# A change to a kernel

A Trainium2 kernel in Tile. Each change is traced through the code before it is run; then its result is given, and at the end why.

## The inputs

From the reference program:

~~~python
kernel_name = 'mk_cond_resid_d2_seqx_r2_b4e9fa'
~~~

The reference program's inputs, by name, type and shape:

~~~text
x: float32 [8, 512, 512]
cond_256: float32 [8, 128]
mask_SxS_bk1: bool [512, 512]
L0_cond_Wq: float32 [512, 512]
L0_cond_Wk: float32 [512, 512]
L0_cond_Wv: float32 [512, 512]
L0_cond_Wo: float32 [512, 512]
L0_cond_rms_scale: float32 [512]
L0_cond_Wc: float32 [1024, 128]
L0_cond_bc: float32 [1024]
L1_cond_q_right: float32 [4, 128]
L1_cond_spectral_gate: float32 [1, 1, 1, 128]
~~~

## The kernel

This version passes the check below.

~~~python
from contextlib import ExitStack
import concourse.bass as bass
import concourse.tile as tile
from concourse import mybir
from concourse._compat import with_exitstack
F32 = mybir.dt.float32
FR = mybir.dt.float32r
I32 = mybir.dt.int32
U8 = mybir.dt.uint8
AF = mybir.ActivationFunctionType
ALU = mybir.AluOpType
AX = mybir.AxisListType
PSUM = bass.MemoryType.PSUM
DRAM = bass.MemoryType.DRAM
B, S, E, P = 8, 512, 512, 128
H, D = 16, 32
NC = E // P
KL = 128
K0 = S - KL
SCALE = D ** -0.5
NEG = -1.0e30
def f32(ap):
    return ap.bitcast(F32)
def small_constants(nc, new, sb, ps, params, wb, mod, nm):
    cond, rms, wc, bc, qr, gate = params
    condT = sb.tile([P, B], F32, name="condT")
    nc.sync.dma_start(condT, cond)
    wcT = new("qh", "wcT", F32, (P, 2 * E))
    nc.sync.dma_start(wcT, wc)
    bcT = sb.tile([P, 8], F32, name="bcT")
    nc.sync.dma_start(bcT, bc)
    rmsT = sb.tile([P, NC], F32, name="rmsT")
    nc.sync.dma_start(rmsT, rms)
    qrT = sb.tile([P, 4], F32, name="qrT")
    nc.sync.dma_start(qrT, qr)
    gateT = sb.tile([P, 1], F32, name="gateT")
    nc.sync.dma_start(gateT, gate)
    sl = sb.tile([P, B], F32, name="sl")
    nc.scalar.activation(sl, condT, AF.Exp, scale=-1.0)
    nc.vector.tensor_scalar_add(sl, sl, 1.0)
    nc.vector.reciprocal(sl, sl)
    nc.vector.tensor_mul(sl, sl, condT)
    pm = ps.tile([P, 8, B], F32, name="pm", tag="pp")
    for j in range(8):
        nc.tensor.matmul(pm[:, j, :], wcT[:, j * P:(j + 1) * P], sl, start=True, stop=True)
    nc.vector.tensor_tensor(mod, pm, bcT.unsqueeze(2).to_broadcast([P, 8, B]), ALU.add)
    nc.vector.tensor_scalar(wb, mod[:, 4:8, :], -1.0, -1.0, ALU.mult, ALU.add)
    nc.vector.tensor_tensor(wb, wb, rmsT.unsqueeze(2).to_broadcast([P, NC, B]), ALU.mult)
    sq = sb.tile([P, B], F32, name="sqq")
    nn = sb.tile([P, 2], F32, name="nn")
    nc.vector.tensor_mul(sq, condT, condT)
    nc.vector.tensor_reduce(nn[:, 0:1], sq, AX.X, ALU.add)
    sq2 = sb.tile([P, 4], F32, name="sq2")
    nc.vector.tensor_mul(sq2, qrT, qrT)
    nc.vector.tensor_reduce(nn[:, 1:2], sq2, AX.X, ALU.add)
    nc.vector.tensor_scalar_add(nn, nn, 1.0e-8)
    rn = sb.tile([P, 2], F32, name="rn")
    tn = sb.tile([P, 2], F32, name="tn")
    nc.scalar.activation(rn, nn, AF.Ln)
    nc.scalar.activation(rn, rn, AF.Exp, scale=-0.5)
    for _ in range(2):
        nc.vector.tensor_mul(tn, rn, rn)
        nc.vector.tensor_mul(tn, tn, nn)
        nc.vector.tensor_scalar(tn, tn, -0.5, 1.5, ALU.mult, ALU.add)
        nc.vector.tensor_mul(rn, rn, tn)
    ql = sb.tile([P, 2, 4], F32, name="ql4")
    qq = sb.tile([P, 2, 4], F32, name="qr4")
    nc.vector.tensor_scalar(ql[:, 0, :], condT[:, 0:4], rn[:, 0:1], None, ALU.mult)
    nc.vector.tensor_scalar(ql[:, 1, :], ql[:, 0, :], -1.0, None, ALU.mult)
    nc.vector.tensor_scalar(qq[:, 0, :], qrT, rn[:, 1:2], None, ALU.mult)
    nc.vector.tensor_scalar(qq[:, 0, :], qq[:, 0, :], gateT, None, ALU.mult)
    nc.vector.tensor_scalar(qq[:, 1, :], qq[:, 0, :], -1.0, None, ALU.mult)
    left = [[(0, 0), (1, 1), (2, 1), (3, 1)], [(1, 0), (0, 0), (3, 1), (2, 0)],
            [(2, 0), (3, 0), (0, 0), (1, 1)], [(3, 0), (2, 1), (1, 0), (0, 0)]]
    right = [[(0, 0), (1, 0), (2, 0), (3, 0)], [(1, 1), (0, 0), (3, 1), (2, 0)],
             [(2, 1), (3, 0), (0, 0), (1, 1)], [(3, 1), (2, 1), (1, 0), (0, 0)]]
    lm = sb.tile([P, 4, 4], F32, name="lm")
    rm = sb.tile([P, 4, 4], F32, name="rm")
    for i in range(4):
        for j in range(4):
            c, s = left[i][j]
            nc.vector.tensor_copy(lm[:, i, j:j + 1], ql[:, s, c:c + 1])
            c, s = right[i][j]
            nc.vector.tensor_copy(rm[:, i, j:j + 1], qq[:, s, c:c + 1])
    tm = sb.tile([P, 4, 4], F32, name="tm")
    for k in range(4):
        dst = nm if k == 0 else tm
        nc.vector.tensor_tensor(dst, lm[:, :, k:k + 1].to_broadcast([P, 4, 4]),
                                rm[:, k:k + 1, :].to_broadcast([P, 4, 4]), ALU.mult)
        if k:
            nc.vector.tensor_add(nm, nm, tm)
    for i in range(4):
        nc.vector.tensor_scalar_add(nm[:, i, i:i + 1], nm[:, i, i:i + 1], 1.0)
@with_exitstack
def tile_kernel(ctx, tc, xT, xk, cond, mask, wq, wk, wv, wo, rms, wc, bc, qr, gate, cst, hot, yT):
    nc = tc.nc
    nc.scalar.preload_act_table_set("natural_log_exp_and_others")
    cs = ctx.enter_context(tc.tile_pool(name="cs", bufs=1))
    fi = cs.tile([1, 1], I32, name="fi")
    consts = cs.tile([P, 2 * P + 1], F32, name="consts")
    nc.sync.dma_start(consts, cst)
    ident, iota = consts[:, 0:P], consts[:, P:2 * P + 1]
    ones = cs.tile([P, P], F32, name="ones")
    nc.vector.memset(ones, 1.0)
    eps = cs.tile([P, 1], F32, name="eps")
    nc.vector.memset(eps, 1.0e-6)
    wb = cs.tile([P, NC, B], F32, name="wb")
    mod = cs.tile([P, 8, B], F32, name="mod")
    nm = cs.tile([P, 4, 4], F32, name="nm")
    shared = (ident, ones, eps, wb, mod, nm)
    params = (cond, rms, wc, bc, qr, gate)
    narrow_path(tc, xT, xk, mask, wq, wk, wv, wo, iota, hot, params, yT, shared, fi)
    wide = nc.values_load(fi[0:1, 0:1], min_val=0, max_val=1 << 26)
    with tc.If(wide > 0):
        wide_path(tc, xT, mask, wq, wk, wv, wo, yT, shared)
def read_mask(nc, new, sb, ps, mask, iota, ident, ones, fi, sel, deadb):
    m0 = new("mt", "m0", U8)
    mc = sb.tile([P, 1], U8, name="mc")
    nc.sync.dma_start(m0[:, K0:S], mask[0:1, K0:S].to_broadcast([P, KL]))
    nc.sync.dma_start(mc, mask[0:1, K0:S].rearrange("o t -> t o"))
    m0f = new("nw2", "m0f")
    nc.vector.tensor_copy(deadb, m0[:, K0:S])
    livec = sb.tile([P, 1], F32, name="livec")
    nc.vector.tensor_copy(livec, mc)
    fl = sb.tile([P, 4], F32, name="fl")
    nc.vector.tensor_reduce(fl[:, 2:3], deadb, AX.X, ALU.min)
    nc.vector.tensor_scalar(deadb, deadb, fl[:, 2:3], None, ALU.subtract)
    nc.vector.tensor_scalar(livec, livec, fl[:, 2:3], -1.0, ALU.subtract, ALU.mult)
    nc.vector.tensor_scalar(livec, livec, 1.0, None, ALU.add)
    lv = new("nw", "lv", F32, (P, KL))
    nc.vector.tensor_scalar(lv, deadb, -1.0, 1.0, ALU.mult, ALU.add)
    nc.vector.tensor_mul(lv, lv, iota[:, 0:P])
    nc.vector.tensor_reduce(fl[:, 3:4], lv, AX.X, ALU.max)
    oh = sb.tile([P, 1], F32, name="oh")
    nc.vector.tensor_mul(oh, livec, iota[:, P:P + 1])
    nc.vector.tensor_tensor(oh, oh, fl[:, 3:4], ALU.is_equal)
    nc.vector.tensor_scalar(sel, ident, livec, None, ALU.mult)
    nc.vector.scalar_tensor_tensor(sel, deadb, oh, sel, ALU.mult, ALU.add)
    def flag():
        mk = new("nw2", "mk", U8, (P, NC, S))
        nc.sync.dma_start(mk, mask.rearrange("(c p) t -> p c t", p=P))
        nc.sync.dma_start(m0[:, 0:K0], mask[0:1, 0:K0].to_broadcast([P, K0]))
        nc.vector.tensor_copy(m0f[:, 0:K0], m0[:, 0:K0])
        nc.vector.tensor_reduce(fl[:, 1:2], m0f[:, 0:K0], AX.X, ALU.add)
        nc.vector.tensor_scalar(fl[:, 2:3], fl[:, 2:3], float(K0), None, ALU.add)
        nc.vector.tensor_tensor(fl[:, 2:3], fl[:, 2:3], fl[:, 1:2], ALU.subtract)
        for c in range(NC):
            df = new("nw", f"df{c}")
            nc.vector.tensor_tensor(df, mk[:, c, :], m0, ALU.not_equal)
            nc.vector.tensor_reduce(fl[:, 0:1], df, AX.X, ALU.add)
            nc.vector.tensor_add(fl[:, 2:3], fl[:, 2:3], fl[:, 0:1])
        pf = ps.tile([1, 1], F32, name="pf", tag="pp")
        nc.tensor.matmul(pf, fl[:, 2:3], ones[:, 0:1], start=True, stop=True)
        nc.vector.tensor_copy(fi, pf)
    return flag
def finish_rstd(nc, ps, ssq, v, r, ones, eps, eng):
    pss = ps.tile([P, S], F32, name="pss", tag="pp")
    nc.tensor.matmul(pss, ones, ssq, start=True, stop=True)
    nc.scalar.activation(v, pss, AF.Identity, bias=eps, scale=1.0 / E)
    nc.scalar.activation(r, v, AF.Ln)
    nc.scalar.activation(r, r, AF.Exp, scale=-0.5)
    eng.tensor_tensor(v, v, r, ALU.mult)
    eng.tensor_tensor(v, v, r, ALU.mult)
    eng.tensor_scalar(v, v, -0.5, 1.5, ALU.mult, ALU.add)
    eng.tensor_tensor(r, r, v, ALU.mult)
def finish_x1(nc, o, r, x, b, c, wb, mod):
    nc.vector.tensor_tensor(o, o, r, ALU.mult)
    nc.scalar.activation(o, o, AF.Identity, bias=mod[:, c, b:b + 1], scale=wb[:, c, b:b + 1])
    nc.gpsimd.tensor_tensor(o, o, x, ALU.add)
def finish_y(nc, y, x1, b, i, nm, yT):
    nc.scalar.activation(y, x1[0], AF.Copy, scale=nm[:, i, 0:1])
    for j in range(1, NC):
        nc.vector.scalar_tensor_tensor(y, x1[j], nm[:, i, j:j + 1], y, ALU.mult, ALU.add)
    nc.sync.dma_start(yT[b, :, i, :], y)
def narrow_path(tc, xT, xk, mask, wq, wk, wv, wo, iota, hot, params, yT, shared, fi):
    nc = tc.nc
    ident, ones, eps, wb, mod, nm = shared
    with ExitStack() as ctx:
        keep = ctx.enter_context(tc.tile_pool(name="keep", bufs=1))
        sb = ctx.enter_context(tc.tile_pool(name="sb", bufs=1))
        dr = ctx.enter_context(tc.tile_pool(name="dr", bufs=1, space=DRAM))
        ps = ctx.enter_context(tc.tile_pool(name="ps", bufs=2, space=PSUM))
        BUFS = {"raw": 2, "a": 12, "wq": 16, "qh": 2, "ql": 1, "xh": 6, "xl": 6, "o": 8, "p": 6, "y": 2,
                "nw": 2, "nw2": 2, "v": 2, "xres": 1, "mt": 1, "mx": 2, "ss": 1, "rstd": 1}
        def new(tag, name, dt=F32, shape=(P, S)):
            return sb.tile(list(shape), dt, name=name, tag=tag, bufs=BUFS[tag])
        qst = [keep.tile([P, 4, 2, S], FR, name=f"qst{i}") for i in range(2)]
        kst = [keep.tile([P, 4, 2, KL], FR, name=f"kst{i}") for i in range(2)]
        kbd = [keep.tile([P, 2, 4, KL], FR, name=f"kbd{i}") for i in range(2)]
        sel = keep.tile([P, P], F32, name="sel")
        deadb = keep.tile([P, KL], F32, name="deadb")
        kd = [dr.tile([B, 2, P, 2, KL], F32, name=f"kd{i}") for i in range(2)]
        vd = dr.tile([B, P, E], F32, name="vd")
        split = {}
        flag = read_mask(nc, new, keep, ps, mask, iota, ident, ones, fi, sel, deadb)
        def load_split(key, w, tag, engs):
            split[key] = ([], [])
            for c in range(NC):
                if c % 2 == 0:
                    raw = new("raw", f"raw_{key}{c}", F32, (P, 2, E))
                    nc.sync.dma_start(raw, w[:, c:c + 2, :])
                h = new(tag, f"{key}h{c}", FR)
                l = new(tag, f"{key}l{c}", FR)
                nc.scalar.copy(h, raw[:, c % 2, :])
                engs[c % len(engs)].tensor_tensor(l, raw[:, c % 2, :], f32(h), ALU.subtract)
                split[key][0].append(h)
                split[key][1].append(l)
        GB = 4
        xr = {}
        xks = {}
        def load_xk(g):
            for i in range(GB):
                xr[g, i] = new("o", f"xr{g}{i}")
                nc.sync.dma_start(xr[g, i], xk[g * GB + i])
        def gather(g):
            for e in range(NC):
                h = new("xh", f"xkh{g}{e}", FR, (P, GB, KL))
                l = new("xl", f"xkl{g}{e}", FR, (P, GB, KL))
                pg = ps.tile([P, GB, KL], F32, name=f"pg{g}{e}", tag="pp")
                for i in range(GB):
                    nc.tensor.matmul(pg[:, i, :], xr[g, i][:, e * P:(e + 1) * P], sel, start=True, stop=True)
                nc.scalar.copy(h, pg)
                nc.vector.tensor_tensor(l, pg, f32(h), ALU.subtract)
                xks[g, e] = (h, l)
        def passes(key, x, e):
            (h, l), (xh, xl) = (split[key][0][e], split[key][1][e]), x
            return (h, xh), (l, xh), (h, xl)
        def key_chunk(g, c):
            if True:
                pk = ps.tile([P, GB, KL], F32, name=f"pk{g}{c}", tag="pm" if c % 2 else "ps")
                for e in range(NC):
                    for n, (w, x) in enumerate(passes("k", xks[g, e], e)):
                        nc.tensor.matmul(pk, w[:, c * P:(c + 1) * P], x,
                                         start=(e == 0 and n == 0), stop=(e == NC - 1 and n == 2))
                kh = new("p", f"kh{g}{c}", FR, (P, GB, KL))
                kl = new("p", f"kl{g}{c}", FR, (P, GB, KL))
                nc.scalar.copy(kh, pk)
                nc.vector.tensor_tensor(kl, pk, f32(kh), ALU.subtract)
                for n, t in enumerate((kh, kl)):
                    nc.sync.dma_start(kd[n][g * GB:(g + 1) * GB, c // 2, :, c % 2, :].rearrange("b p t -> p b t"), f32(t))
        def value_part(g, i):
            if True:
                pv = ps.tile([P, E], F32, name=f"pv{g}{i}", tag="pp")
                for e in range(NC):
                    for n, (w, x) in enumerate(passes("v", xks[g, e], e)):
                        nc.tensor.matmul(pv, x[:, i, :], w,
                                         start=(e == 0 and n == 0), stop=(e == NC - 1 and n == 2))
                vs = new("y", f"vs{g}{i}")
                nc.scalar.copy(vs, pv)
                nc.sync.dma_start(vd[g * GB + i], vs)
        load_xk(0)
        load_split("k", wk, "a", [nc.gpsimd, nc.vector])
        gather(0)
        for c in range(NC):
            key_chunk(0, c)
        load_split("v", wv, "wq", [nc.gpsimd, nc.vector])
        for i in range(GB):
            value_part(0, i)
        load_xk(1)
        hotf = new("qh", "hotf", F32, (8, 8 * KL))
        hotr = new("qh", "hotr", FR, (8, 8 * KL))
        biasr = new("rstd", "biasr", FR, (1, KL))
        nc.sync.dma_start(hotf, hot)
        nc.scalar.copy(hotr, hotf)
        nc.scalar.activation(biasr, deadb[0:1, :], AF.Copy, scale=NEG)
        for i in range(2):
            nc.gpsimd.memset(f32(kbd[i]), 0.0)
            nc.sync.dma_start(f32(qst[i][104:105]).rearrange("p h c (k t) -> p (h c k) t", t=P),
                              ones[0:1, :].unsqueeze(1).to_broadcast([1, 8 * NC, P]))
            nc.sync.dma_start(f32(kst[i][96:104]).rearrange("p h c k -> p (h c k)"), f32(hotr))
            nc.sync.dma_start(f32(kst[i][104:105]).rearrange("p h c k -> p (h c) k"),
                              f32(biasr).unsqueeze(1).to_broadcast([1, 8, KL]))
        gather(1)
        load_split("q", wq, "wq", [nc.gpsimd, nc.vector])
        NS = B * NC
        x_split, q_pair, q_max, p_of, v_of, a_of, o_of, ssum, x_res, rs = {}, {}, {}, {}, {}, {}, {}, {}, {}, {}
        po_of = {}
        def split_x(b, e0):
            raw = new("raw", f"xraw{b}_{e0}", F32, (P, 2, S))
            nc.sync.dma_start(raw, xT[b, :, e0:e0 + 2, :])
            for e in (e0, e0 + 1):
                early = b == 0 and e0
                h = new("a" if early else "xh", f"xh{b}_{e}", FR)
                l = new("a" if early else "xl", f"xl{b}_{e}", FR)
                nc.scalar.copy(h, raw[:, e - e0, :])
                nc.gpsimd.tensor_tensor(l, raw[:, e - e0, :], f32(h), ALU.subtract)
                x_split[b, e] = (h, l)
        def load_keys(p):
            b, i = p // 2, p % 2
            for n, src in enumerate((0, 0, 1)):
                nc.sync.dma_start(f32(kst[i][32 * n:32 * n + 32]).rearrange("d h c t -> d h (c t)"),
                                  kd[src][b, i].rearrange("(h d) c t -> d h (c t)", d=D))
        def load_diagonals(p):
            b, i = p // 2, p % 2
            for h in range(4):
                nc.sync.dma_start(f32(kbd[i][32 * h:32 * h + 32, :, h, :]), kd[0][b, i, 32 * h:32 * h + 32])
        def load_values(b):
            v_of[b] = new("v", f"v{b}")
            nc.sync.dma_start(v_of[b], vd[b])
        def q_ops(g):
            b, c = divmod(g, NC)
            p, cc = divmod(g, 2)
            if cc == 0:
                q_pair[p] = (new("qh", f"qh{p}", FR, (P, 2, S)), new("ql", f"ql{p}", FR, (P, 2, S)))
            pq = ps.tile([P, S], F32, name=f"pq{g}", tag="pp")
            def mm(e, n):
                w, x = passes("q", x_split[b, e], e)[n]
                nc.tensor.matmul(pq, w[:, c * P:(c + 1) * P], x,
                                 start=(e == 0 and n == 0), stop=(e == NC - 1 and n == 2))
            def end():
                qh, ql = q_pair[p]
                nc.scalar.copy(qh[:, cc, :], pq)
                nc.vector.tensor_tensor(ql[:, cc, :], pq, f32(qh[:, cc, :]), ALU.subtract)
            return [lambda e=e, n=n: mm(e, n) for e in range(NC) for n in range(3)] + [end]
        def stack_q(p):
            qh, ql = q_pair[p]
            for n, t in enumerate((qh, ql, qh)):
                for h in range(4):
                    nc.sync.dma_start(f32(qst[p % 2][32 * n:32 * n + 32, h, :, :]), f32(t[32 * h:32 * h + 32, :, :]))
        def max_ops(g):
            p, cc = divmod(g, 2)
            if cc == 0:
                q_max[p] = new("mx", f"mx{p}", F32, (P, NC, 4, 2))
            mx = q_max[p]
            def one(sc):
                pm = ps.tile([P, 4, KL], F32, name=f"pm{g}_{sc}", tag="pm")
                nc.tensor.matmul(pm, q_pair[p][0][:, cc, sc * P:(sc + 1) * P], kbd[p % 2][:, cc, :, :],
                                 start=True, stop=True)
                nc.vector.tensor_reduce(mx[:, sc, :, cc], pm, AX.X, ALU.max)
            return [lambda sc=sc: one(sc) for sc in range(NC)]
        def stack_max(p):
            mx = q_max[p]
            pt = ps.tile([8, S], F32, name=f"pt{p}", tag="pm")
            for sc in range(NC):
                nc.tensor.transpose(pt[:, sc * P:(sc + 1) * P], mx[:, sc].rearrange("p h c -> p (h c)"), ident)
            mt = new("mt", f"mt{p}", FR, (8, S))
            nc.scalar.copy(mt, pt)
            nc.sync.dma_start(f32(qst[p % 2][96:104]).rearrange("p h c s -> p (h c) s"),
                              f32(mt).unsqueeze(1).to_broadcast([8, 8, S]))
        def st_ops(g):
            p, cc = divmod(g, 2)
            p_of[g] = []
            def one(h):
                pst = ps.tile([P, S], F32, name=f"pst{g}_{h}", tag="ps")
                nc.tensor.matmul(pst, kst[p % 2][0:105, h, cc, :], qst[p % 2][0:105, h, cc, :],
                                 start=True, stop=True)
                pr = new("p", f"p{g}_{h}")
                nc.scalar.activation(pr, pst, AF.Exp, scale=SCALE)
                p_of[g].append(pr)
            return [lambda h=h: one(h) for h in range(4)]
        def av(g):
            b, c = divmod(g, NC)
            pav = ps.tile([P, S], F32, name=f"pav{g}", tag="pav", bufs=1)
            psm = ps.tile([P, S], F32, name=f"psm{g}", tag="psm", bufs=1)
            for h in (3, 2, 1, 0):
                nc.tensor.matmul(psm[32 * h:32 * h + 32, :], ones[:, 0:32], p_of[g][h], start=True, stop=True,
                                 tile_position=(0, 32 * h))
            for h in (3, 2, 1, 0):
                nc.tensor.matmul(pav[32 * h:32 * h + 32, :], v_of[b][:, c * P + 32 * h:c * P + 32 * h + 32],
                                 p_of[g][h], start=True, stop=True, tile_position=(0, 32 * h))
            r = new("nw", f"r{g}")
            t = new("nw2", f"t{g}")
            nc.scalar.activation(r, psm, AF.Ln)
            nc.scalar.activation(r, r, AF.Exp, scale=-1.0)
            nc.vector.tensor_tensor(t, psm, r, ALU.mult)
            nc.vector.scalar_tensor_tensor(r, t, 2.0, r, ALU.subtract, ALU.mult)
            nc.vector.tensor_tensor(t, pav, r, ALU.mult)
            ah = new("a", f"ah{g}", FR)
            al = new("a", f"al{g}", FR)
            nc.gpsimd.tensor_scalar(ah, t, 1.0, 0.0, ALU.mult, ALU.add)
            nc.gpsimd.tensor_tensor(al, t, f32(ah), ALU.subtract)
            a_of[g] = (ah, al)
        def wo_mm(b, oc, e, n):
            if (b, oc) not in po_of:
                tag = "pp" if b < B - 1 or oc > 1 else "pm"
                po_of[b, oc] = ps.tile([P, S], F32, name=f"po{b}_{oc}", tag=tag)
            w, a = passes("o", a_of[b * NC + e], e)[n]
            nc.tensor.matmul(po_of[b, oc], w[:, oc * P:(oc + 1) * P], a,
                             start=(e == 0 and n == 0), stop=(e == NC - 1 and n == 2))
        def wo_end(b, oc):
            po = po_of[b, oc]
            o = o_of[b, oc] = new("o", f"o{b}_{oc}")
            nc.scalar.copy(o, po)
            if oc == 0:
                ssum[b] = new("ss", f"ss{b}")
                nc.scalar.activation(ssum[b], po, AF.Square)
            else:
                q = new("nw", f"sq{b}_{oc}")
                nc.scalar.activation(q, po, AF.Square)
                nc.gpsimd.tensor_tensor(ssum[b], ssum[b], q, ALU.add)
        def wo_ops(b, oc):
            return ([lambda e=e, n=n: wo_mm(b, oc, e, n) for e in range(NC) for n in range(3)]
                    + [lambda: wo_end(b, oc)])
        def rstd_of(b):
            rs[b] = new("rstd", f"rstd{b}")
            finish_rstd(nc, ps, ssum[b], new("nw", f"v{b}"), rs[b], ones, eps,
                        nc.gpsimd if b < B - 1 else nc.vector)
        def load_res(b, c):
            t = new("xres", f"xres{b}_{c}", F32, (P, 2, S))
            nc.sync.dma_start(t, xT[b, :, c:c + 2, :])
            x_res[b, c], x_res[b, c + 1] = t[:, 0, :], t[:, 1, :]
        def x1(b, c):
            finish_x1(nc, o_of[b, c], rs[b], x_res[b, c], b, c, wb, mod)
        def y_out(b, i):
            finish_y(nc, new("y", f"y{b}_{i}"), [o_of[b, c] for c in range(NC)], b, i, nm, yT)
        def spread(streams):
            at = []
            for k, (ops, lo, hi) in enumerate(streams):
                for n, op in enumerate(ops):
                    at.append((lo + (hi - lo) * (n + 0.5) / len(ops), k, n, op))
            for _, _, _, op in sorted(at, key=lambda t: t[:3]):
                op()
        def at_batch(g, lag):
            b, i = divmod(g - lag, NC)
            return (b, i) if 0 <= b < B else (None, i)
        split_x(0, 0)
        split_x(0, 2)
        for g in range(-4, NS + 12):
            st = []
            pr, odd = divmod(g, 2)
            if g < 0:
                st.append(([lambda: key_chunk(1, g + 4)], 0.0, 0.3))
                st.append(([lambda: value_part(1, g + 4)], 0.3, 1.0))
            if g == -1:
                st.append(([flag, lambda: small_constants(nc, new, keep, ps, params, wb, mod, nm)], 0.9, 1.0))
            if g == 0:
                st.append(([lambda: load_split("o", wo, "wq", [nc.gpsimd, nc.vector])], 0.0, 0.2))
            if 0 <= g - 1 < NS:
                st.append(([lambda: av(g - 1)], 0.0, 0.1))
            if not odd and 0 <= pr + 2 < NS // 2:
                st.append(([lambda: load_diagonals(pr + 2)], 0.0, 0.05))
            if not odd and 0 <= pr + 1 < NS // 2:
                st.append(([lambda: load_keys(pr + 1)], 0.0, 0.05))
            if odd and 0 <= pr + 1 < NS // 2:
                st.append(([lambda: stack_max(pr + 1)], 0.0, 0.1))
            if 0 <= g + 4 < NS:
                st.append((q_ops(g + 4), 0.05, 0.6))
            b, i = at_batch(g, -5)
            if b is not None and i == 0 and b > 0:
                st.append(([lambda e=e: split_x(b, e) for e in (0, 2)], 0.0, 0.7))
            b2, i = at_batch(g, -1)
            if b2 is not None and i == 0:
                st.append(([lambda: load_values(b2)], 0.5, 0.6))
            if odd and 0 <= pr + 2 < NS // 2:
                st.append(([lambda: stack_q(pr + 2)], 1.0, 1.0))
            if 0 <= g < NS:
                st.append((st_ops(g), 0.05, 0.95))
            if 0 <= g + 3 < NS:
                st.append((max_ops(g + 3), 0.1, 1.0))
            b3, i3 = at_batch(g, 5)
            if b3 is not None:
                st.append((wo_ops(b3, i3), 0.4, 1.0))
            b4, i4 = at_batch(g, 9)
            if b4 is not None:
                ops = {0: [lambda: load_res(b4, 0), lambda: rstd_of(b4), lambda: x1(b4, 0), lambda: x1(b4, 1),
                           lambda: load_res(b4, 2)],
                       1: [lambda: x1(b4, 2), lambda: x1(b4, 3), lambda: y_out(b4, 0)],
                       2: [lambda: y_out(b4, 1), lambda: y_out(b4, 2)],
                       3: [lambda: y_out(b4, 3)]}[i4]
                st.append((ops, 0.0, 0.9))
            spread(st)
def wide_path(tc, xT, mask, wq, wk, wv, wo, yT, shared):
    nc = tc.nc
    ident, ones, eps, wb, mod, nm = shared
    with ExitStack() as ctx:
        sb = ctx.enter_context(tc.tile_pool(name="wsb", bufs=1))
        ps = ctx.enter_context(tc.tile_pool(name="wps", bufs=2, space=PSUM))
        w = {}
        for key, src in (("q", wq), ("k", wk), ("v", wv), ("o", wo)):
            w[key] = sb.tile([P, NC, E], F32, name=f"w_{key}")
            nc.sync.dma_start(w[key], src)
        mk = sb.tile([P, NC, S], U8, name="wmk")
        nc.sync.dma_start(mk, mask.rearrange("(c p) t -> p c t", p=P))
        mb = sb.tile([P, NC, S], F32, name="wmb")
        nc.vector.tensor_copy(mb, mk)
        nc.vector.tensor_scalar(mb, mb, NEG, None, ALU.mult)
        for b in range(B):
            x = sb.tile([P, NC, S], F32, name=f"wx{b}", tag="wx")
            nc.sync.dma_start(x, xT[b])
            qk = {}
            for key in ("q", "k"):
                t = qk[key] = sb.tile([P, NC, S], F32, name=f"w{key}T{b}", tag=f"w{key}T")
                for c in range(NC):
                    pp = ps.tile([P, S], F32, name=f"wp{key}{b}{c}", tag="pp")
                    for e in range(NC):
                        nc.tensor.matmul(pp, w[key][:, e, c * P:(c + 1) * P], x[:, e, :],
                                         start=(e == 0), stop=(e == NC - 1))
                    nc.scalar.copy(t[:, c, :], pp)
            v = sb.tile([P, NC, E], F32, name=f"wv{b}", tag="wvv")
            for c in range(NC):
                pp = ps.tile([P, E], F32, name=f"wpv{b}{c}", tag="pp")
                for e in range(NC):
                    nc.tensor.matmul(pp, x[:, e, c * P:(c + 1) * P], w["v"][:, e, :],
                                     start=(e == 0), stop=(e == NC - 1))
                nc.scalar.copy(v[:, c, :], pp)
            a = sb.tile([P, NC, S], F32, name=f"wa{b}", tag="wa")
            for h in range(H):
                c, r0 = h // 4, 32 * (h % 4)
                pt = sb.tile([P, NC, S], F32, name=f"wpt{b}{h}", tag="wpt", bufs=2)
                for sc in range(NC):
                    pss = ps.tile([P, S], F32, name=f"wps{b}{h}{sc}", tag="pm")
                    nc.tensor.matmul(pss, qk["q"][r0:r0 + 32, c, sc * P:(sc + 1) * P], qk["k"][r0:r0 + 32, c, :],
                                     start=True, stop=True, tile_position=(r0, 0))
                    s = sb.tile([P, S], F32, name=f"ws{b}{h}{sc}", tag="ws", bufs=2)
                    nc.vector.scalar_tensor_tensor(s, pss, SCALE, mb[:, sc, :], ALU.mult, ALU.add)
                    st = sb.tile([P, 3], F32, name=f"wst{b}{h}{sc}", tag="wst", bufs=2)
                    nc.vector.tensor_reduce(st[:, 0:1], s, AX.X, ALU.max)
                    nc.vector.tensor_scalar(st[:, 1:2], st[:, 0:1], 0.1 * NEG, -1.0, ALU.max, ALU.mult)
                    nc.scalar.activation(s, s, AF.Exp, bias=st[:, 1:2])
                    nc.vector.tensor_reduce(st[:, 2:3], s, AX.X, ALU.add)
                    nc.vector.reciprocal(st[:, 2:3], st[:, 2:3])
                    nc.vector.tensor_scalar(s, s, st[:, 2:3], -1.0, ALU.mult, ALU.mult)
                    ptr = ps.tile([P, NC, P], F32, name=f"wptr{b}{h}{sc}", tag="ps")
                    for kc in range(NC):
                        nc.tensor.transpose(ptr[:, kc, :], s[:, kc * P:(kc + 1) * P], ident)
                    nc.scalar.copy(pt[:, :, sc * P:(sc + 1) * P], ptr)
                pav = ps.tile([32, S], F32, name=f"wpav{b}{h}", tag="pav", bufs=1)
                for kc in range(NC):
                    nc.tensor.matmul(pav, v[:, kc, 32 * h:32 * h + 32], pt[:, kc, :],
                                     start=(kc == 0), stop=(kc == NC - 1))
                ah = sb.tile([32, S], F32, name=f"wah{b}{h}", tag="wah", bufs=2)
                nc.scalar.copy(ah, pav)
                nc.sync.dma_start(a[r0:r0 + 32, c, :], ah)
            ss = sb.tile([P, S], F32, name=f"wss{b}", tag="wss")
            os = []
            for oc in range(NC):
                pp = ps.tile([P, S], F32, name=f"wpo{b}{oc}", tag="pp")
                for e in range(NC):
                    nc.tensor.matmul(pp, w["o"][:, e, oc * P:(oc + 1) * P], a[:, e, :],
                                     start=(e == 0), stop=(e == NC - 1))
                o = sb.tile([P, S], F32, name=f"wo{b}{oc}", tag="wo", bufs=4)
                nc.scalar.copy(o, pp)
                os.append(o)
                if oc == 0:
                    nc.scalar.activation(ss, o, AF.Square)
                else:
                    q = sb.tile([P, S], F32, name=f"wsq{b}{oc}", tag="wsq")
                    nc.scalar.activation(q, o, AF.Square)
                    nc.vector.tensor_add(ss, ss, q)
            v = sb.tile([P, S], F32, name=f"wms{b}", tag="wsq")
            r = sb.tile([P, S], F32, name=f"wr{b}", tag="wr")
            finish_rstd(nc, ps, ss, v, r, ones, eps, nc.vector)
            for c in range(NC):
                finish_x1(nc, os[c], r, x[:, c, :], b, c, wb, mod)
            for i in range(NC):
                finish_y(nc, sb.tile([P, S], F32, name=f"wy{b}{i}", tag="wy", bufs=2), os, b, i, nm, yT)
def kernel(x, cond_256, mask_SxS_bk1, L0_cond_Wq, L0_cond_Wk, L0_cond_Wv, L0_cond_Wo, L0_cond_rms_scale,
           L0_cond_Wc, L0_cond_bc, L1_cond_q_right, L1_cond_spectral_gate):
    import numpy as np
    import concourse.bacc as bacc
    from concourse.bass_utils import run_bass_kernel_spmd
    def lay(w):
        return np.asarray(w).T.reshape(NC, P, E).transpose(1, 0, 2)
    x = np.asarray(x)
    cst = np.zeros((P, 2 * P + 1), np.float32)
    cst[:, 0:P] = np.eye(P)
    cst[:, P:2 * P] = np.arange(1, P + 1)
    cst[:, 2 * P] = np.arange(1, P + 1)
    hot = np.zeros((8, 8, KL), np.float32)
    hot[np.arange(8), np.arange(8)] = -1.0
    host = {
        "xT": x.transpose(0, 2, 1).reshape(B, NC, P, S).transpose(0, 2, 1, 3),
        "xk": x[:, K0:, :],
        "cond": np.asarray(cond_256).T,
        "mask": np.asarray(mask_SxS_bk1),
        "wq": lay(L0_cond_Wq),
        "wk": lay(L0_cond_Wk),
        "wv": lay(L0_cond_Wv),
        "wo": lay(L0_cond_Wo),
        "rms": np.asarray(L0_cond_rms_scale).reshape(NC, P).T,
        "wc": np.asarray(L0_cond_Wc).T,
        "bc": np.asarray(L0_cond_bc).reshape(8, P).T,
        "qr": np.asarray(L1_cond_q_right).T,
        "gate": np.asarray(L1_cond_spectral_gate).reshape(1, P).T,
        "cst": cst,
        "hot": hot.reshape(8, 8 * KL),
    }
    nc = bacc.Bacc("TRN2", target_bir_lowering=False, num_devices=1)
    arrays, args = {}, []
    for name, a in host.items():
        a = np.ascontiguousarray(a)
        arrays[f"in_{name}"] = a
        args.append(nc.dram_tensor(f"in_{name}", a.shape, mybir.dt.from_np(a.dtype), kind="ExternalInput").ap())
    args.append(nc.dram_tensor("out_y", (B, P, NC, S), F32, kind="ExternalOutput").ap())
    with tile.TileContext(nc, schedule_with_timeline_sim=True) as tc:
        tile_kernel(tc, *args)
    r = run_bass_kernel_spmd(nc, [arrays], core_ids=[0])
    y = np.asarray(r.results[0]["out_y"])
    return y.transpose(0, 3, 2, 1).reshape(B, S, E)
~~~

## The check

Each version is built for the chip and then run in the instruction-level simulator with its race detector on. The run must end, and the outputs must be finite and agree with the reference within bounds. A version can fail by a data race, a semaphore race, a deadlock, NaN or inf, wrong values, a read of memory that it has not written, or a refusal by the build. The simulator fills memory that was never written with NaN and refuses most reads of bytes that still belong to an earlier tile. Tile gives a tile its slot at its first write; tiles of one tag take their slots in the order in which the code first writes them, while other ready work may be reordered; a deadlock over slots is found when the kernel is built.

## Change 1, to the kernel above

~~~diff
--- before.py
+++ after.py
@@ -153,8 +153,7 @@
         nc.tensor.matmul(pf, fl[:, 2:3], ones[:, 0:1], start=True, stop=True)
         nc.vector.tensor_copy(fi, pf)
     return flag
-def finish_rstd(nc, ps, ssq, v, r, ones, eps, eng):
-    pss = ps.tile([P, S], F32, name="pss", tag="pp")
+def finish_rstd(nc, pss, ssq, v, r, ones, eps, eng):
     nc.tensor.matmul(pss, ones, ssq, start=True, stop=True)
     nc.scalar.activation(v, pss, AF.Identity, bias=eps, scale=1.0 / E)
     nc.scalar.activation(r, v, AF.Ln)
@@ -192,6 +191,7 @@
         kd = [dr.tile([B, 2, P, 2, KL], F32, name=f"kd{i}") for i in range(2)]
         vd = dr.tile([B, P, E], F32, name="vd")
         split = {}
+        ctx.enter_context(tc.manual_schedule(engines={mybir.EngineType.PE}))
         flag = read_mask(nc, new, keep, ps, mask, iota, ident, ones, fi, sel, deadb)
         def load_split(key, w, tag, engs):
             split[key] = ([], [])
@@ -210,12 +210,17 @@
         xks = {}
         def load_xk(g):
             for i in range(GB):
-                xr[g, i] = new("o", f"xr{g}{i}")
+                if g == 0:
+                    xr[g, i] = new("o", f"xr{g}{i}")
+                else:
+                    if i % 2 == 0:
+                        t = new("qh", f"xr{g}{i}", F32, (P, 2, E))
+                    xr[g, i] = t[:, i % 2, :]
                 nc.sync.dma_start(xr[g, i], xk[g * GB + i])
         def gather(g):
             for e in range(NC):
-                h = new("xh", f"xkh{g}{e}", FR, (P, GB, KL))
-                l = new("xl", f"xkl{g}{e}", FR, (P, GB, KL))
+                h = new("o" if g else "xh", f"xkh{g}{e}", FR, (P, GB, KL))
+                l = new("o" if g else "xl", f"xkl{g}{e}", FR, (P, GB, KL))
                 pg = ps.tile([P, GB, KL], F32, name=f"pg{g}{e}", tag="pp")
                 for i in range(GB):
                     nc.tensor.matmul(pg[:, i, :], xr[g, i][:, e * P:(e + 1) * P], sel, start=True, stop=True)
@@ -251,27 +256,10 @@
         load_xk(0)
         load_split("k", wk, "a", [nc.gpsimd, nc.vector])
         gather(0)
+        load_xk(1)
+        load_split("q", wq, "wq", [nc.gpsimd, nc.vector])
         for c in range(NC):
             key_chunk(0, c)
-        load_split("v", wv, "wq", [nc.gpsimd, nc.vector])
-        for i in range(GB):
-            value_part(0, i)
-        load_xk(1)
-        hotf = new("qh", "hotf", F32, (8, 8 * KL))
-        hotr = new("qh", "hotr", FR, (8, 8 * KL))
-        biasr = new("rstd", "biasr", FR, (1, KL))
-        nc.sync.dma_start(hotf, hot)
-        nc.scalar.copy(hotr, hotf)
-        nc.scalar.activation(biasr, deadb[0:1, :], AF.Copy, scale=NEG)
-        for i in range(2):
-            nc.gpsimd.memset(f32(kbd[i]), 0.0)
-            nc.sync.dma_start(f32(qst[i][104:105]).rearrange("p h c (k t) -> p (h c k) t", t=P),
-                              ones[0:1, :].unsqueeze(1).to_broadcast([1, 8 * NC, P]))
-            nc.sync.dma_start(f32(kst[i][96:104]).rearrange("p h c k -> p (h c k)"), f32(hotr))
-            nc.sync.dma_start(f32(kst[i][104:105]).rearrange("p h c k -> p (h c) k"),
-                              f32(biasr).unsqueeze(1).to_broadcast([1, 8, KL]))
-        gather(1)
-        load_split("q", wq, "wq", [nc.gpsimd, nc.vector])
         NS = B * NC
         x_split, q_pair, q_max, p_of, v_of, a_of, o_of, ssum, x_res, rs = {}, {}, {}, {}, {}, {}, {}, {}, {}, {}
         po_of = {}
@@ -393,7 +381,8 @@
                     + [lambda: wo_end(b, oc)])
         def rstd_of(b):
             rs[b] = new("rstd", f"rstd{b}")
-            finish_rstd(nc, ps, ssum[b], new("nw", f"v{b}"), rs[b], ones, eps,
+            pss = ps.tile([P, S], F32, name=f"pss{b}", tag="pp" if b < B - 3 else "ps")
+            finish_rstd(nc, pss, ssum[b], new("nw", f"v{b}"), rs[b], ones, eps,
                         nc.gpsimd if b < B - 1 else nc.vector)
         def load_res(b, c):
             t = new("xres", f"xres{b}_{c}", F32, (P, 2, S))
@@ -413,52 +402,110 @@
         def at_batch(g, lag):
             b, i = divmod(g - lag, NC)
             return (b, i) if 0 <= b < B else (None, i)
-        split_x(0, 0)
-        split_x(0, 2)
-        for g in range(-4, NS + 12):
+        def last_rows():
+            hotf = new("ql", "hotf", F32, (8, 8 * KL))
+            hotr = new("xres", "hotr", FR, (8, 8 * KL))
+            biasr = new("rstd", "biasr", FR, (1, KL))
+            nc.sync.dma_start(hotf, hot)
+            nc.scalar.copy(hotr, hotf)
+            nc.scalar.activation(biasr, deadb[0:1, :], AF.Copy, scale=NEG)
+            for i in range(2):
+                nc.gpsimd.memset(f32(kbd[i]), 0.0)
+                nc.sync.dma_start(f32(qst[i][104:105]).rearrange("p h c (k t) -> p (h c k) t", t=P),
+                                  ones[0:1, :].unsqueeze(1).to_broadcast([1, 8 * NC, P]))
+                nc.sync.dma_start(f32(kst[i][96:104]).rearrange("p h c k -> p (h c k)"), f32(hotr))
+                nc.sync.dma_start(f32(kst[i][104:105]).rearrange("p h c k -> p (h c) k"),
+                                  f32(biasr).unsqueeze(1).to_broadcast([1, 8, KL]))
+        def last_batch():
+            b = B - 1
+            xs = []
+            for c in (0, 2):
+                load_res(b, c)
+            for oc in range(NC):
+                for n in range(3):
+                    wo_mm(b, oc, NC - 1, n)
+            pss = ps.tile([P, S], F32, name=f"pss{b}", tag="ps")
+            for oc in range(NC):
+                po = po_of[b, oc]
+                q = new("nw" if oc % 2 else "nw2", f"sq{b}_{oc}")
+                nc.scalar.activation(q, po, AF.Square)
+                nc.tensor.matmul(pss, ones, q, start=(oc == 0), stop=(oc == NC - 1))
+                o_of[b, oc] = new("xh", f"o{b}_{oc}")
+                nc.vector.tensor_copy(o_of[b, oc], po)
+            v, r = new("nw", f"v{b}"), new("rstd", f"rstd{b}")
+            nc.scalar.activation(v, pss, AF.Identity, bias=eps, scale=1.0 / E)
+            nc.scalar.activation(r, v, AF.Ln)
+            nc.scalar.activation(r, r, AF.Exp, scale=-0.5)
+            nc.vector.tensor_tensor(v, v, r, ALU.mult)
+            nc.vector.scalar_tensor_tensor(v, v, -0.5, r, ALU.mult, ALU.mult)
+            nc.vector.scalar_tensor_tensor(r, v, 1.5, r, ALU.add, ALU.mult)
+            rs[b] = r
+            for c in range(NC):
+                x1(b, c)
+            for i in range(NC):
+                y_out(b, i)
+        for g in range(-3, NS + 1):
             st = []
             pr, odd = divmod(g, 2)
-            if g < 0:
-                st.append(([lambda: key_chunk(1, g + 4)], 0.0, 0.3))
-                st.append(([lambda: value_part(1, g + 4)], 0.3, 1.0))
-            if g == -1:
-                st.append(([flag, lambda: small_constants(nc, new, keep, ps, params, wb, mod, nm)], 0.9, 1.0))
+            if g == -3:
+                split_x(0, 0)
+                split_x(0, 2)
+                load_split("v", wv, "wq", [nc.gpsimd, nc.vector])
+                last_rows()
+            if -3 <= g < 0:
+                st.append(([lambda i=i: value_part(0, i) for i in ((0, 1), (2,), (3,))[g + 3]], 0.2, 0.8))
+                st.append(([(lambda: gather(1)) if g == -3 else (lambda: None)]
+                           + [lambda c=c: key_chunk(1, c) for c in ((0,), (1,), (2, 3))[g + 3]], 0.2, 1.0))
+            if 0 <= g < 4:
+                st.append(([lambda: value_part(1, g)], 0.4, 1.0))
             if g == 0:
+                st.append(([lambda: small_constants(nc, new, keep, ps, params, wb, mod, nm)], 0.9, 1.0))
+            if g == -2:
+                st.append(([flag], 0.9, 1.0))
+            if g == 4:
                 st.append(([lambda: load_split("o", wo, "wq", [nc.gpsimd, nc.vector])], 0.0, 0.2))
             if 0 <= g - 1 < NS:
                 st.append(([lambda: av(g - 1)], 0.0, 0.1))
-            if not odd and 0 <= pr + 2 < NS // 2:
+            if odd and 0 <= pr + 2 < NS // 2:
                 st.append(([lambda: load_diagonals(pr + 2)], 0.0, 0.05))
             if not odd and 0 <= pr + 1 < NS // 2:
                 st.append(([lambda: load_keys(pr + 1)], 0.0, 0.05))
+                st.append(([lambda: stack_q(pr + 1)], 1.0, 1.0))
             if odd and 0 <= pr + 1 < NS // 2:
-                st.append(([lambda: stack_max(pr + 1)], 0.0, 0.1))
-            if 0 <= g + 4 < NS:
-                st.append((q_ops(g + 4), 0.05, 0.6))
-            b, i = at_batch(g, -5)
-            if b is not None and i == 0 and b > 0:
+                st.append(([lambda: stack_max(pr + 1)], 1.1, 1.1))
+            if 0 <= g + 3 < NS:
+                st.append((q_ops(g + 3), 0.05, 0.6))
+            b, i = divmod(g + 4, NC)
+            if 0 < b < B and i == 0:
                 st.append(([lambda e=e: split_x(b, e) for e in (0, 2)], 0.0, 0.7))
-            b2, i = at_batch(g, -1)
-            if b2 is not None and i == 0:
-                st.append(([lambda: load_values(b2)], 0.5, 0.6))
-            if odd and 0 <= pr + 2 < NS // 2:
-                st.append(([lambda: stack_q(pr + 2)], 1.0, 1.0))
+            bv, i = divmod(g + 1, NC)
+            if bv < B and g >= -1 and i == 0:
+                st.append(([lambda: load_values(bv)], 0.5, 0.6))
             if 0 <= g < NS:
-                st.append((st_ops(g), 0.05, 0.95))
-            if 0 <= g + 3 < NS:
-                st.append((max_ops(g + 3), 0.1, 1.0))
-            b3, i3 = at_batch(g, 5)
-            if b3 is not None:
-                st.append((wo_ops(b3, i3), 0.4, 1.0))
-            b4, i4 = at_batch(g, 9)
-            if b4 is not None:
-                ops = {0: [lambda: load_res(b4, 0), lambda: rstd_of(b4), lambda: x1(b4, 0), lambda: x1(b4, 1),
-                           lambda: load_res(b4, 2)],
-                       1: [lambda: x1(b4, 2), lambda: x1(b4, 3), lambda: y_out(b4, 0)],
-                       2: [lambda: y_out(b4, 1), lambda: y_out(b4, 2)],
-                       3: [lambda: y_out(b4, 3)]}[i4]
-                st.append((ops, 0.0, 0.9))
+                st.append((st_ops(g), 0.15, 0.95))
+            if 0 <= g + 2 < NS:
+                st.append((max_ops(g + 2), 0.1, 1.0))
+            bw, i = divmod(g - 5, NC)
+            if bw >= 0 and g < 29:
+                st.append((wo_ops(bw, i), 0.4, 1.0))
+            if g in (29, 30):
+                for oc in ((0, 1), (2, 3))[g - 29]:
+                    st.append((wo_ops(B - 2, oc), 0.1, 0.9))
+            if g in (31, 32):
+                st.append(([lambda oc=oc, e=e, n=n: wo_mm(B - 1, oc, e, n) for e in range(g - 29)
+                            for oc in ((0, 1), (2, 3))[g - 31] for n in range(3)], 0.2, 1.0))
+                if g == 32:
+                    st.append(([lambda oc=oc, n=n: wo_mm(B - 1, oc, 2, n) for oc in (0, 1) for n in range(3)], 0.2, 1.0))
+            bf, i = divmod(g - 9, NC)
+            fin = [lambda b: load_res(b, 0), rstd_of, lambda b: x1(b, 0), lambda b: x1(b, 1), lambda b: load_res(b, 2),
+                   lambda b: x1(b, 2), lambda b: x1(b, 3), lambda b: y_out(b, 0), lambda b: y_out(b, 1),
+                   lambda b: y_out(b, 2), lambda b: y_out(b, 3)]
+            if bf >= 0 and g < 29:
+                st.append(([lambda f=f: f(bf) for f in (fin[0:5], fin[5:8], fin[8:10], fin[10:])[i]], 0.0, 0.9))
+            if 29 <= g < 33:
+                st.append(([lambda f=f: f(B - 3 + (g - 29) // 2) for f in (fin[0:7], fin[7:])[(g - 29) % 2]], 0.0, 0.9))
             spread(st)
+        last_batch()
 def wide_path(tc, xT, mask, wq, wk, wv, wo, yT, shared):
     nc = tc.nc
     ident, ones, eps, wb, mod, nm = shared
@@ -539,7 +586,8 @@
                     nc.vector.tensor_add(ss, ss, q)
             v = sb.tile([P, S], F32, name=f"wms{b}", tag="wsq")
             r = sb.tile([P, S], F32, name=f"wr{b}", tag="wr")
-            finish_rstd(nc, ps, ss, v, r, ones, eps, nc.vector)
+            pss = ps.tile([P, S], F32, name=f"wpss{b}", tag="pp")
+            finish_rstd(nc, pss, ss, v, r, ones, eps, nc.vector)
             for c in range(NC):
                 finish_x1(nc, os[c], r, x[:, c, :], b, c, wb, mod)
             for i in range(NC):
~~~

### Trace

1. Hunks in order.
   - `finish_rstd` takes `pss` as an argument.
   - `tc.manual_schedule(engines={mybir.EngineType.PE})` is entered.
   - `load_xk(1)` uses tag "qh", and `gather(1)` outputs use tag "o".
   - The q split moves ahead of `key_chunk(0, c)`. The v split, `last_rows` and `value_part(0, i)` move into the loop.
   - `rstd_of` makes `pss` on "pp" for b < 5, else on "ps".
   - `last_rows` uses "ql" (hotf), "xres" (hotr) and "rstd" (biasr).
   - `last_batch` is new.
   - The loop runs g = -3..32 with new lags.
   - The wide path makes its own `wpss`.

2. Space. Each renamed tile matches the size of its new tag. xr1 tiles are 2·512·4 = 4096 B, like `qh`. xkh1/xkl1 are 4·128·4 = 2048 B, like `o`. hotf and hotr are 4096 B per partition, like `ql` and `xres`. PSUM stays pp 2, pm 2, ps 2, pav 1, psm 1 = 8 banks. No growth.

3. PE order. With PE taken as fixed in code order, one way to a deadlock is a PE instruction that waits for the release of a slot still held by a later PE instruction. The tags below are walked for that. The printed lines do not show the internals of `manual_schedule`, so nothing is guessed about them.

4. Tag "o", 8 slots. xr0 takes 4, and xkh1/xkl1 for e = 0, 1 take 4. e = 2, 3 need xr0 released, which follows `gather(0)`. `o0_0` at g=5 needs xkh1, last read by `value_part(1, 3)` at g=3. Later, o(b+2) starts at g=13+4b, after `y_out(b,3)` at g=12+4b. o6 at g=29 follows `y_out(4,3)` at g=28. Batch 7 uses "xh", whose last matmul readers are `q_ops(31)` at g=28.

5. Tag "qh", 2 slots. Two xr1 tiles fill it. qh0 is first written by `q_ops(0)`'s end, at 0.05+0.55·12.5/13 = 0.58 of g=-3; `gather(1)` is at 0.4. qh1 is filled from g=-1. wcT at g=0, 0.9, needs qh0: its readers are `stack_q(0)` (g=-2) and `max_ops(0)`, `max_ops(1)` (g=-2, -1), all earlier. qh2 at g=1 follows wcT's matmuls. No cycle.

6. Tag "a", 12 slots. k takes 8 and the early x of batch 0 takes 4. ah0 at g=1 follows `key_chunk(1, 3)` at g=-1. ah0..al5 fill 12, so ah6 (`av(6)`, g=7) waits for `wo_ops(0,3)` e=0 at g=8. PE must first pass `av(7)`: psm6 and pav6 are freed by Vector writing t6 in t4's slot, and t7 takes t5's, so PE reaches the wo matmuls. At the end, 24..27 plus 28, 29 make 12. ah30 at g=31 follows `wo_ops(B - 2, 3)` at g=30.

7. "wq": q 8 + v 8 = 16. The o split at g=4 takes v's slots after `value_part(1,3)` at g=3, and is used at g=5. "xh", 6: four xkh0 and xh0_0, xh0_1. At g=0 batch 1 takes the xkh0 slots, since `value_part(0,3)` was at g=-1. At g=4 two tiles of batch 2 wait for `q_ops(7)` in that iteration, and `q_ops(8)` is at g=5. That works.

8. "pp", 2 banks. At g=9, pq12 holds one from 0.07 to 0.58, and pss0 at 0.27 takes the other after `wo_end(0,3)`. po1_0 from 0.42 needs pss0 read by ScalarE into v0, in a "nw" slot freed by the ssum add that pss0 itself awaits. At g=-3 pq0 holds one bank while pv and four pg cycle through the other. At g=29, 30 two po fill pp, but `q_ops` ended at g=28 and pss5 is on "ps". At g=31 po7_0, po7_1 use pm, whose last tile was `stack_max(15)` at g=29. po7_2, po7_3 use pp at g=32.

9. Is attention data written before it is read? `load_diagonals(0)` runs at g=-3, after `last_rows` zeroes kbd and after `key_chunk(0, c)` wrote kd; `max_ops(0)` is at g=-2. `load_keys(p)` and `stack_q(p)` are at g=2p-2, after `st_ops(2p-3)` last read those buffers. `stack_q` at 1.0 follows `q_ops(2p+1)` at 0.58. `stack_max(p)` at 1.1 of g=2p-1 follows the last `max_ops(2p+1)` at 0.89. `st_ops(2p)` is at g=2p. `load_values(0)` at g=-1 follows vd[0] written at g=-3; batch 4 at g=15 follows `value_part(1, 0)` at g=0. ql (1 slot): hotf, then ql0; each ql(p+1) at g=2p-1 follows `stack_q(p)`.

10. "mt", 1 slot: m0 is last read by `flag`, now at g=-2, and mt0 comes at g=-1. The pf matmul thus precedes `pt0` on PE, so fixed order creates no circular wait. mod, wb and nm are set at g=0 and first used at g=9.

11. Do the loop closures see the right values? All lambdas run in `spread(st)` inside the same iteration. `i` is reassigned, but `wo_ops(bw, i)` and `[i]` are evaluated at once; the split lambdas keep `b`, which is not reassigned. The fin lambdas have their own `b`. Bounds: wo batch 5 at g=25..28, fin batch 4 at g=25..28, batches 5 and 6 at g=29..32.

12. Final accumulation. oc 0, 1 get e=0,1 at g=31, e=2 at g=32, e=3 in `last_batch`. oc 2, 3 get e=0..2 at g=32, then e=3. Each has 12 matmuls with one start and one stop, in its own bank. The Trainium skill's PSUM page says a first matmul clears bits over its whole bank, so separate banks keep the open groups safe; pss7 has its own "ps" bank too.

13. `last_batch` writes xres7_2 in code before x1 reads xres7_0, with one "xres" slot. Could this hang? The second load waits for x1(7,0) and x1(7,1). Those need r and xres7_0, nothing from the second load, so the wait ends. Square and `tensor_copy` read the same po bank from two engines; the skill's PSUM page calls simultaneous reads a collision, but Tile orders same-bank accesses of one tensor.

14. Values. v·r, then ·(-0.5)·r, then (+1.5)·r equals the old refinement. ssq summed by four ones-matmuls equals ones times the sum. New Vector operands have at most one PSUM input; GpSimd touches only SBUF.

15. Weighing: no cycle, stale read or lost group was found. The riskiest access is the double `load_res(b, c)` on the single "xres" slot, closed by `x1` reading only `x_res[b, c]`. The forecast is a pass, with remaining doubt over the fixed PE order.

Verdict before the run: it passes the check (chance of passing: 84 in 100).

### Result

The version passed the check.

## Why change 1 passed

A near version deadlocked:

~~~text
DeadlockException: Deadlock detected!
Tile xres5_2_4008 (needed by I-4009, InstDMACopy from kernel.py::389) is waiting for a slot of tag 'xres' of pool 'sb' (bufs=1); all of that tag's slots are held by xres5_0_3957.
Tile pss_3967 (needed by I-3968, InstMatmult from kernel.py::158) is waiting for a slot of tag 'pp' of pool 'ps' (bufs=2); all of that tag's slots are held by po6_0_3959, po6_1_3961.
If the tiles on a line above must be live at the same time, raise bufs= for their tag or give some of them another tag.
  line 632, in kernel: with tile.TileContext(nc, schedule_with_timeline_sim=True) as tc:
~~~

From that version to this one:

~~~diff
--- before.py
+++ after.py
@@ -154,6 +154,5 @@
         nc.vector.tensor_copy(fi, pf)
     return flag
-def finish_rstd(nc, ps, ssq, v, r, ones, eps, eng):
-    pss = ps.tile([P, S], F32, name="pss", tag="pp")
+def finish_rstd(nc, pss, ssq, v, r, ones, eps, eng):
     nc.tensor.matmul(pss, ones, ssq, start=True, stop=True)
     nc.scalar.activation(v, pss, AF.Identity, bias=eps, scale=1.0 / E)
@@ -383,5 +382,6 @@
         def rstd_of(b):
             rs[b] = new("rstd", f"rstd{b}")
-            finish_rstd(nc, ps, ssum[b], new("nw", f"v{b}"), rs[b], ones, eps,
+            pss = ps.tile([P, S], F32, name=f"pss{b}", tag="pp" if b < B - 3 else "ps")
+            finish_rstd(nc, pss, ssum[b], new("nw", f"v{b}"), rs[b], ones, eps,
                         nc.gpsimd if b < B - 1 else nc.vector)
         def load_res(b, c):
@@ -587,5 +587,6 @@
             v = sb.tile([P, S], F32, name=f"wms{b}", tag="wsq")
             r = sb.tile([P, S], F32, name=f"wr{b}", tag="wr")
-            finish_rstd(nc, ps, ss, v, r, ones, eps, nc.vector)
+            pss = ps.tile([P, S], F32, name=f"wpss{b}", tag="pp")
+            finish_rstd(nc, pss, ss, v, r, ones, eps, nc.vector)
             for c in range(NC):
                 finish_x1(nc, os[c], r, x[:, c, :], b, c, wb, mod)
~~~

The tightest place is g = 29. `wo_ops(B - 2, oc)` runs for oc 0 and 1 over 0.1 to 0.9, so `po6_0` and `po6_1` first write at 0.1 + 0.8·0.5/13 = 0.131 and finish near 0.87. `rstd_of(5)`, second of the seven `fin[0:7]` operations, falls at 0.9·1.5/7 = 0.193, between their matmuls.

The near version allocated `pss` on "pp" (`bufs=2`) inside `finish_rstd`. Its message says `pss_3967` waits while `po6_0_3959` and `po6_1_3961` hold every "pp" slot. Likely mechanism: with PE under `manual_schedule`, the `pss` matmul stands ahead of the po6 matmuls that must finish before a slot is freed. The other line, `xres5_2_4008` behind `xres5_0_3957`, follows: `x1(5, 0)` and `x1(5, 1)` need `rs[5]`, which needs `pss`.

`tag="pp" if b < B - 3 else "ps"` puts `pss5` and `pss6` on "ps". There `pst` tiles are freed by their `Exp`, which needs no po6 matmul. Batches 0 to 4 can stay on "pp": at g = 25, `pss4` at 0.27 meets only `pq28`, and `po5_0` starts at 0.42.

The deciding rule is the message's slot wait, together with the code's PE order. The wide-path hunk keeps "pp" and only fits the new signature.

On a chip. No chip run of this version is shown, and a pass in the simulator leaves that open.

The trace in hindsight. The forecast was right, and step 8 decided it: "two po fill pp, but `q_ops` ended at g=28 and pss5 is on "ps"". That is exactly the exclusion the near version lacked, although step 15 named the "xres" reload in `last_batch` as riskiest instead.

Two small slips: step 10 says "mod, wb and nm are set at g=0 and first used at g=9"; once set, `nm` is first read by `y_out(0, 0)` in `fin[5:8]`, at g = 10. Step 5 puts wcT at 0.9 of g=0, but a single operation over 0.9 to 1.0 falls at 0.95. Both conclusions stand.

Step 3 took PE order as fixed without `manual_schedule` printed; the deadlock message fits that assumption. The pass settles the doubt over PE order and the "xres" wait in step 13 for the build.

To carry over. When matmul groups are interleaved under a hand-fixed PE order, place each PSUM tile's first write and last matmul on the timeline, and check that a tile first written between them does not need a slot of the tag those groups already fill.
